# A change to a kernel

A Trainium2 kernel in raw Bass. Each change is traced through the code before it is run; then its result is given, and at the end why.

## The inputs

From the reference program:

~~~python
kernel_name = 'mk_macaron_d1_jaxref_r8_7475c8'
~~~

The reference program's inputs, by name, type and shape:

~~~text
L0_attn_x: float32 [2, 512, 256]
L0_attn_Wq: float32 [256, 128]
L0_attn_Wk: float32 [256, 128]
L0_attn_Wkg1: float32 [256, 16]
L0_attn_Wkg2: float32 [16, 128]
L0_attn_bkg2: float32 [128]
L0_attn_Wv: float32 [256, 256]
L0_attn_Wg: float32 [256, 256]
L0_attn_bg: float32 [256]
L0_attn_Wo: float32 [256, 256]
L0_attn_ln1_w: float32 [256]
L0_attn_ln2_w: float32 [256]
L0_attn_W1: float32 [256, 704]
L0_attn_W3: float32 [256, 704]
L0_attn_W2: float32 [704, 256]
L0_ffn_weight: float32 [256, 256]
L0_ffn_bias: float32 [256]
~~~

## The kernel

This version passes the check below. Parts that the changes do not touch are left out, as marked.

~~~python
from contextlib import ExitStack
import numpy as np
import concourse.bass as bass
from concourse import mybir
F32 = mybir.dt.float32
F32R = mybir.dt.float32r
BF16 = mybir.dt.bfloat16
I32 = mybir.dt.int32
ALU = mybir.AluOpType
ACT = mybir.ActivationFunctionType
AX = mybir.AxisListType
P = 128
B, L, D = 2, 512, 256
KC = D // P
NT = L // P
H = 16
KD = D // 2 // H
HD = D // H
RANK = 16
HID = 704
NH = 6
LAST = HID - (NH - 1) * P
OCT = P // H
QMAX = 127.0
ROUND = 12582912.0
EPS = 1e-5
NORMALIZER = 16.0
KSCALE = float(D // H) ** -0.5
STAGES = 3
VB = 10
AHEAD = 5
PIECES = [("v0", 256), ("v1", 256), ("k", 256), ("q", 256), ("g0", 256), ("g1", 256)]
FULL = HID - LAST
PIECES2 = [("o", 512), ("w1a", FULL), ("w3a", FULL), ("w1b", FULL), ("w3b", FULL), ("wl", 4 * LAST),
           ("w2a", 768), ("w2b", 768)]
PE_FIRST = ("ffn", "xnT", "v", "z", "k", "q", "g", "mean", "var", "wo", "up", "down")
def schedule():
    def pe(*stage):
        return ("pe", *stage)
    def split(*names):
        return [("split", p) for p in names]
    def halves(kind, *where):
        return [(kind, *where, 0), (kind, *where, 1)]
    s = [("consts",), ("quant", 1, 0, 0), ("xqT", 1, 0, 0), ("small",), ("wquant",), pe("ffn", 1, 0, 0),
         ("quant", 1, 0, 1), ("xqT", 1, 0, 1), pe("ffn", 1, 0, 1), *split("v0", "v1"),
         ("ffn", 1, 0, 0), ("reload", 0), ("reload", 1), ("moments", 0, 0), *split("k", "q"),
         ("ffn", 1, 0, 1), ("moments", 0, 1), ("gatew",), *split("g0", "g1", "o"),
         ("norm1", 0, 0), ("norm1", 0, 1),
         pe("xnT", 1, 0, 0), pe("xnT", 1, 0, 1), ("xnT", 1, 0, 0), ("xnT", 1, 0, 1), *split("w1a", "w3a"),
         pe("v", 0, 0), pe("k", 0), pe("z", 0), pe("v", 0, 1), pe("q", 0), pe("g", 0, 0), pe("g", 0, 1),
         ("v", 0, 0), *[("load", 0, d) for d in range(OCT)],
         ("quant", 1, 1, 0), ("quant", 1, 1, 1), ("k", 0), ("z", 0), ("decay", 0), ("v", 0, 1),
         *[("load", 0, d) for d in range(OCT, VB)],
         *[("kv", 0, d) for d in range(AHEAD)],
         ("g", 0, 0), ("g", 0, 1),
         ("xqT", 1, 1, 0), pe("ffn", 1, 1, 0), ("xqT", 1, 1, 1), pe("ffn", 1, 1, 1), ("xin", 0, 0), ("xin", 0, 1)]
    def total(b, d):
        s.append(("sum", b, d))
        n = b * HD + d + VB
        if n < 2 * HD:
            s.append(("load", *divmod(n, HD)))
# ... lines 62 to 111 left out
    s += [pe("mean", 1), pe("up", 0, 3), ("mean", 1), ("up", 0, 3), pe("var", 1), pe("down", 0, 1), ("var", 1),
          pe("up", 0, 4), pe("down", 0, 2), ("gate", 1), pe("down", 0, 3), pe("wo", 1, 0), pe("wo", 1, 1),
          ("up", 0, 4), pe("up", 0, 5), ("wo", 1, 0), ("wo", 1, 1), pe("down", 0, 4), ("up", 0, 5),
          ("norm2", 1, 0), ("norm2", 1, 1), pe("xnT", 2, 1, 0), pe("xnT", 2, 1, 1), pe("down", 0, 5),
          ("skip", 0, 0), ("skip", 0, 1),
          ("xnT", 2, 1, 0), ("xnT", 2, 1, 1), pe("up", 1, 0), ("down", 0, 0), ("quant", 2, 0, 0), ("xqT", 2, 0, 0),
          ("up", 1, 0), pe("ffn", 2, 0, 0), pe("up", 1, 1), ("down", 0, 1), ("up", 1, 1), ("quant", 2, 0, 1),
          ("xqT", 2, 0, 1), ("ffn", 2, 0, 0), ("skip", 1, 0), ("skip", 1, 1)]
    for n in range(2, NH):
        s += [pe("down", 1, n - 2), pe("up", 1, n), ("up", 1, n)]
        if n == 2:
            s += [pe("ffn", 2, 0, 1), ("ffn", 2, 0, 1)]
    s += [pe("down", 1, NH - 2), pe("down", 1, NH - 1),
          ("down", 1, 0), ("quant", 2, 1, 0), ("xqT", 2, 1, 0), ("down", 1, 1), pe("ffn", 2, 1, 0), ("quant", 2, 1, 1),
          ("xqT", 2, 1, 1), ("ffn", 2, 1, 0), pe("ffn", 2, 1, 1), ("ffn", 2, 1, 1)]
    return s
LAG = 2
SCHEDULE = schedule()
def nth(*stage):
    same = [s for s in SCHEDULE if s[0] == stage[0]]
    return same.index(stage) + 1
def bank_plan():
    uses, turn = [], 0
    def take(key, numbers):
        nonlocal turn
        uses.append((key, numbers[turn % len(numbers)]))
        turn += 1
    for s in SCHEDULE:
        if s[0] == "pe":
            s = s[1:]
        elif s[0] in PE_FIRST:
            continue
        kind = s[0]
        after = kind in ("mean", "var", "wo", "up") or kind in ("xqT", "ffn", "xnT") and s[1] == 2
        b = s[2] if kind in ("xqT", "ffn", "xnT") else s[1] if kind in (*PE_FIRST, "decay", "sum") else 0
        free = [4, 5, 6, 7] if kind == "up" and b and s[2] > 2 else [[6, 7], [4, 5]][b] if after else [[6, 7, 4, 5], [6, 7]][b]
        if kind == "wquant":
            take(("wqT",), free)
            take(("ws",), free)
# ... lines 151 to 153 left out
        elif kind in ("xqT", "ffn", "xnT", "v", "k", "mean", "var", "wo", "z", "g"):
# ... lines 155 to 175 left out
PLAN = bank_plan()
def macaron_block(nc, x, Wq, Wk, Wkg1, Wkg2, bkg2, Wv, Wg, bg, Wo, ln1_w, ln2_w, W1, W3, W2,
                  ffn_weight, ffn_bias, out):
    ctx = ExitStack()
    with ctx:
        def sb(name, shape, dt=F32):
            return ctx.enter_context(nc.sbuf_tensor(name, shape, dt))
        def sem(name):
            return ctx.enter_context(nc.semaphore(name))
        x_in = sb("x_in", [P, NT, D])
        x1 = sb("x1", [P, B, NT, D])
        xin = sb("xin", [P, B, NT, D])
        cen = sb("cen", [P, NT, D])
        nrm = sb("nrm", [P, NT, D])
        xq = sb("xq", [P, NT, D], BF16)
        xqT = sb("xqT", [P, KC, L], BF16)
        xT_hi = sb("xT_hi", [P, KC, L], F32R)
        xT_lo = sb("xT_lo", [P, KC, L], F32R)
# ... lines 194 to 210 left out
        W = {}
        for name, cols in PIECES + PIECES2 + [("gw", D)]:
            W[name] = (sb(f"{name}_hi", [P, cols], F32R), sb(f"{name}_lo", [P, cols], F32R))
        ident = sb("ident", [P, P])
        ident_bf = sb("ident_bf", [P, P], BF16)
        ones = sb("ones", [P, P])
        zeros = sb("zeros", [1, P], BF16)
        headmean = sb("headmean", [P, P])
        pick = sb("pick", [P, 2, 32])
        w_in = sb("w_in", [P, 2, D])
        wq_bf = sb("wq_bf", [P, 2, D], BF16)
        wqT = sb("wqT", [P, KC, D], BF16)
        wdiag = sb("wdiag", [P, 2, P])
        half_ws = sb("half_ws", [P, D])
# ... lines 225 to 229 left out
        bgc = sb("bgc", [P, 2])
        lnw = sb("lnw", [P, 2, KC])
        epsc = sb("epsc", [P, 1])
        wst = sb("wst", [P, 8])
        half_exp = sb("half_exp", [P, 2, 2])
        stats = sb("stats", [P, NT, 6])
        mv = sb("mv", [P, B, NT, 2])
        var = sb("var", [P, B, NT])
        amax = sb("amax", [P, B, NT])
        xs = sb("xs", [P, B, NT])
        inv = sb("inv", [P, B, NT])
        nvar = sb("nvar", [P, B, 2, 2, 2])
        nrs = sb("nrs", [P, B, 2, 2, 2])
# ... lines 243 to 245 left out
        bank = [ctx.enter_context(nc.psum_tensor(f"bank{i}", [P, L], F32)) for i in range(8)]
        filled = [sem(f"filled{i}") for i in range(8)]
        x_loaded = [sem(f"x_loaded{i}") for i in range(B)]
        centered = sem("centered")
        staged = [sem(f"staged{i}") for i in range(STAGES)]
        stage_hi = sem("stage_hi")
        stage_lo = sem("stage_lo")
        w_loaded = sem("w_loaded")
        small_loaded = sem("small_loaded")
        bias_loaded = sem("bias_loaded")
        kg_loaded = sem("kg_loaded")
        const_step = sem("const_step")
        wq_ready = sem("wq_ready")
        wqT_ready = sem("wqT_ready")
        diag_ready = sem("diag_ready")
        ws_ready = sem("ws_ready")
# ... lines 262 to 264 left out
        vector_step = sem("vector_step")
        scalar_step = sem("scalar_step")
        pool_step = sem("pool_step")
        matrices_ready = sem("matrices_ready")
        moments_ready = sem("moments_ready")
        xs_ready = sem("xs_ready")
        nvar_ready = sem("nvar_ready")
        nrs_ready = sem("nrs_ready")
# ... lines 273 to 276 left out
        graw_ready = sem("graw_ready")
        sg_ready = sem("sg_ready")
        xb_ready = sem("xb_ready")
        xq_ready = sem("xq_ready")
        xqT_ready = sem("xqT_ready")
# ... lines 282 to 296 left out
        qs_ready = sem("qs_ready")
        summed = sem("summed")
        o_ready = sem("o_ready")
# ... lines 300 to 360 left out
        def to_fill(eng, key):
            number, _, former = PLAN[key]
            if former:
                eng.wait_ge(*read_by(former))
            return bank[number], filled[number]
        def complete(eng, key):
            number, fills, _ = PLAN[key]
            eng.wait_ge(filled[number], fills)
            return bank[number]
        def former_hid_used(eng, i):
            b, n = divmod(i - 2, NH)
            if n < NH - 1:
                eng.wait_ge(h_lo_ready, (NH - 1) * b + n + 1)
            else:
                eng.wait_ge(last_lo_ready, b + 1)
# ... lines 376 to 401 left out
        ALLP = PIECES + PIECES2
        COLS = dict(ALLP)
        PIECE_NO = {name: i for i, (name, _) in enumerate(ALLP)}
        def piece_views(name, split, source):
            if name in ("v0", "v1", "g0", "g1"):
                return (split.rearrange("p (d h) -> p d h", h=H), source.rearrange("p (h d) -> p d h", d=HD))
            return split, source
        def piece_dma(eng, name):
            i = PIECE_NO[name]
            slot = i % STAGES
            if i >= STAGES:
                eng.wait_ge(stage_hi, i - STAGES + 1)
                eng.wait_ge(stage_lo, i - STAGES + 1)
            for col, src, parts in piece_source(name):
                dst = stage[parts, slot, col:col + int(np.prod(src.shape)) // (parts.stop - parts.start)]
                if len(src.shape) == 3 and name != "o":
                    dst = dst.rearrange("p (k n) -> p k n", k=src.shape[1])
                eng.dma_start(dst, src).then_inc(staged[slot], 16)
        def staged_count(name):
            i = PIECE_NO[name]
            return 16 * sum(len(piece_source(ALLP[j][0])) for j in range(i % STAGES, i + 1, STAGES))
        block = ctx.enter_context(nc.Block())
        @block.sync
        def _(sync):
# ... lines 426 to 430 left out
            for s in SCHEDULE:
# ... lines 432 to 434 left out
                        piece_dma(sync, ALLP[i][0])
                elif s[0] == "reload":
                    j = s[1]
                    sync.wait_ge(centered, j + 1)
                    sync.wait_ge(xb_ready, j + 1)
                    sync.dma_start(x_in[:, 2 * j:2 * j + 2, :],
                                   x[1, j * D:j * D + D, :].rearrange("(i p) c -> p i c", p=P)
                                   ).then_inc(x_loaded[j], 16)
                elif s[0] == "load":
                    _, b, d = s
# ... lines 445 to 460 left out
        def _(pool):
            pool.memset(ident[:, :], 0.0).then_inc(const_step, 1)
            pool.wait_ge(const_step, 1)
            pool.affine_select(out=ident[:, :], in_=ident[:, :], compare_op=ALU.not_equal, fill=1.0,
                               base=0, pattern=[[-1, P]], channel_multiplier=1).then_inc(const_step, 1)
            pool.memset(half_exp[:, :, :], -0.5).then_inc(const_step, 1)
            pool.memset(ones[:, :], 1.0).then_inc(const_step, 1)
            pool.memset(epsc[:, :], EPS).then_inc(const_step, 1)
            pool.memset(pick[:, :, :], 0.0).then_inc(const_step, 1)
            pool.memset(zeros[:, :], 0.0)
            pool.wait_ge(const_step, 6)
            pool.tensor_copy(ident_bf[:, :], ident[:, :]).then_inc(const_step, 1)
            pool.wait_ge(bias_loaded, 16)
            pool.tensor_scalar(half_bias[:, :], half_bias[:, :], 0.5, 0.0, ALU.mult, ALU.add).then_inc(const_step, 1)
            pool.wait_ge(const_step, 8)
            steps = 0
            def step():
                nonlocal steps
                steps += 1
                return steps
            for s in SCHEDULE:
# ... lines 482 to 491 left out
                elif s[0] == "quant":
# ... lines 493 to 495 left out
                    if st == 1:
                        pool.wait_ge(x_loaded[j], 16 * (b + 1))
                        pool.tensor_tensor(x1[:, b, tiles, :], x_in[:, tiles, :], bias, ALU.add).then_inc(xb_ready, 1)
                    else:
                        pool.wait_ge(x2_ready, 2 * b + j + 1)
                        pool.tensor_tensor(xin[:, b, tiles, :], x1[:, b, tiles, :], bias, ALU.add
                                           ).then_inc(x2b_ready, 1)
                elif s[:2] == ("pe", "ffn"):
                    _, _, st, b, j = s
                    tiles = slice(2 * j, 2 * j + 2)
                    pool.wait_ge(moments_ready, nth(*s[1:]))
                    pool.tensor_scalar(var[:, b, tiles], mv[:, b, tiles, 1], 1.0, EPS, ALU.mult, ALU.add
                                       ).then_inc(pool_step, 1)
                    pool.wait_ge(pool_step, step())
                    pool.tensor_tensor(var[:, b, tiles], var[:, b, tiles], half_exp[:, 0, :], ALU.pow
                                       ).then_inc(pool_step, 1)
                    pool.wait_ge(pool_step, step())
                    pool.tensor_tensor(xs[:, b, tiles], amax[:, b, tiles], var[:, b, tiles], ALU.mult
                                       ).then_inc(pool_step, 1)
                    pool.wait_ge(pool_step, step())
                    pool.tensor_scalar(xs[:, b, tiles], xs[:, b, tiles], 1.0 / QMAX, 1e-12, ALU.mult, ALU.max
                                       ).then_inc(xs_ready, 1)
                elif s[0] == "moments":
                    _, b, j = s
                    tiles = slice(2 * j, 2 * j + 2)
                    pool.wait_ge(nvar_ready, 2 * b + j + 1)
                    pool.tensor_tensor(nrs[:, b, j, :, :], nvar[:, b, j, :, :], half_exp[:, :, :], ALU.pow
                                       ).then_inc(nrs_ready, 1)
                    pool.wait_ge(nrs_ready, 2 * b + j + 1)
                    pool.tensor_tensor(nmr[:, b, tiles], mv[:, b, tiles, 0], nrs[:, b, j, 0, :], ALU.mult
                                       ).then_inc(pool_step, 1)
                    pool.wait_ge(pool_step, step())
                    pool.tensor_scalar(nmr[:, b, tiles], nmr[:, b, tiles], -1.0, 0.0, ALU.mult, ALU.add
                                       ).then_inc(nmr_ready, 1)
# ... lines 530 to 564 left out
        def _(act):
            act.dma_start(w_in[:, :, :], ffn_weight.rearrange("(j p) c -> p j c", p=P)).then_inc(w_loaded, 16)
            act.dma_start(half_bias[:, :], ffn_bias.unsqueeze(0).broadcast_to([P, D])).then_inc(bias_loaded, 16)
            steps = 0
            act.preload_act_table_set("natural_log_exp_and_others")
            for s in SCHEDULE:
                if s[0] == "split":
                    name = s[1]
                    i, cols = PIECE_NO[name], COLS[name]
                    slot = i % STAGES
                    act.wait_ge(staged[slot], staged_count(name))
                    out_view, in_view = piece_views(name, W[name][0][:, :], stage[:, slot, 0:cols])
                    act.activation(out_view, in_view, ACT.Copy).then_inc(stage_hi, 1)
                elif s[0] == "small":
                    act.dma_start(kg1[:, :, :], Wkg1.rearrange("(k p) n -> p k n", p=P)).then_inc(kg_loaded, 16)
# ... lines 580 to 585 left out
                        act.dma_start(bgc[:, t:t + 1], bg.rearrange("(h d) -> d h", d=HD)[t * OCT:t * OCT + OCT, :].unsqueeze(2),
                                       allow_slow_non_contiguous=True).then_inc(small_loaded, 16)
                elif s[0] == "wquant":
                    pb = complete(act, ("wqT",))
                    act.activation(wqT[:, :, :].rearrange("p k n -> p (k n)"), pb[:, 0:D].bitcast(BF16),
                                   ACT.Copy).then_inc(wqT_ready, 1)
                    pb = complete(act, ("ws",))
                    act.activation(half_ws[:, :], pb[:, 0:D], ACT.Copy, scale=0.5).then_inc(ws_ready, 1)
                elif s[0] == "gatew":
                    pb = complete(act, ("lowT",))
                    act.activation(kg1T[:, :, :].rearrange("p k n -> p (k n)"), pb[0:RANK, 0:D], ACT.Copy
                                   ).then_inc(kg1T_ready, 1)
                    pb = complete(act, ("low",))
                    act.activation(W["gw"][0][:, :], pb[:, 0:D], ACT.Copy).then_inc(gw_hi_ready, 1)
                elif s[0] == "xqT":
                    _, st, b, j = s
                    n = nth(*s)
                    pb = complete(act, s)
                    if n > 2:
                        complete(act, [q for q in SCHEDULE if q[0] == "ffn"][n - 3])
                    act.activation(xqT[:, :, j * D:j * D + D], pb[:, 0:D].bitcast(BF16).rearrange(
                        "p (k n) -> p k n", k=KC), ACT.Copy).then_inc(xqT_ready, 1)
                elif s[0] == "xin":
                    _, b, j = s
                    act.wait_ge(nmr_ready, 2 * b + j + 1)
                    for c in range(2):
                        i = 2 * j + c
                        act.activation(xin[:, b, i, :], x1[:, b, i, :], ACT.Identity, scale=nrs[:, b, j, 0, c:c + 1],
                                       bias=nmr[:, b, i:i + 1]).then_inc(xin_ready, 1)
                elif s[0] == "xnT":
                    _, st, b, j = s
# ... lines 617 to 713 left out
        def _(pe):
            def product3(dst, lhs, rhs, first, last):
                pe.matmul(dst, lhs[0], rhs[0], start=first, stop=False)
                pe.matmul(dst, lhs[0], rhs[1], start=False, stop=False)
                return pe.matmul(dst, lhs[1], rhs[0], start=False, stop=last)
            def project(key, pieces):
                pb, full = to_fill(pe, key)
                for k in range(KC):
                    mm = product3(pb[:, :], pieces[k], (xT_hi[:, k, :], xT_lo[:, k, :]), k == 0, k == KC - 1)
                mm.then_inc(full, 1)
            def both(name, a, b):
                return (W[name][0][:, a:b], W[name][1][:, a:b])
            pe.wait_ge(const_step, 7)
            for s in SCHEDULE:
                if s[0] == "pe":
                    s = s[1:]
                elif s[0] in PE_FIRST:
                    continue
                if s[0] == "wquant":
                    pe.wait_ge(wq_ready, 1)
                    pb, full = to_fill(pe, ("wqT",))
                    t = pb[:, 0:D].bitcast(BF16).rearrange("p (k n) -> p k n", k=KC)
                    for k in range(KC):
                        for j in range(2):
                            mm = pe.transpose(t[:, k, j * P:j * P + P], wq_bf[:, j, k * P:k * P + P], ident_bf[:, :])
                    mm.then_inc(full, 1)
                    pe.wait_ge(diag_ready, 2)
                    pb, full = to_fill(pe, ("ws",))
                    pe.matmul(pb[:, 0:D], ones[:, :], wdiag[:, :, :].rearrange("p j n -> p (j n)"),
                              start=True, stop=True).then_inc(full, 1)
                elif s[0] == "gatew":
# ... lines 745 to 751 left out
                    for k in range(KC):
                        mm = pe.matmul(pb[:, k * P:k * P + P], kg1T[:, k, :], kg2[:, :], start=True, stop=True)
                    mm.then_inc(full, 1)
                elif s[0] == "xqT":
                    _, st, b, j = s
                    pe.wait_ge(xq_ready, nth(*s))
                    pb, full = to_fill(pe, s)
                    t = pb[:, 0:D].bitcast(BF16).rearrange("p (k n) -> p k n", k=KC)
                    for c in range(2):
                        for k in range(KC):
                            mm = pe.transpose(t[:, k, c * P:c * P + P], xq[:, 2 * j + c, k * P:k * P + P],
                                              ident_bf[:, :])
                    mm.then_inc(full, 1)
                elif s[0] == "ffn":
                    _, st, b, j = s
                    pe.wait_ge(xqT_ready, nth("xqT", st, b, j))
                    pe.wait_ge(wqT_ready, 1)
                    pb, full = to_fill(pe, s)
                    for c in range(2):
# ... lines 771 to 800 left out
                elif s[0] == "sum":
# ... lines 802 to 804 left out
                    j, par = divmod(c, 2)
                    if n == 0:
                        pe.wait_ge(matrices_ready, 3)
                    if c == 0 and b:
                        pe.wait_ge(o_ready, 2 * (b - 1) + t + 1)
                    pe.wait_ge(qs_ready, n + 1)
                    pe.matmul(bank[4 + t][32 * j:32 * j + 32, :], pick[:, par, :], kv[:, n % VB, :],
                              start=(par == 0), stop=(par == 1), tile_position=(0, 32 * j)).then_inc(summed, 1)
# ... lines 813 to 879 left out
        def _(dve):
            steps = 0
            def step():
                nonlocal steps
                steps += 1
                return steps
            def moments(src, b, j):
                for c in range(2):
                    ins = dve.bn_stats(stats[:, 2 * j + c, :], src[:, 2 * j + c, :])
                ins.then_inc(vector_step, 1)
                dve.wait_ge(vector_step, step())
                for c in range(2):
                    ins = dve.bn_aggr(mv[:, b, 2 * j + c, :], stats[:, 2 * j + c, :])
                ins.then_inc(vector_step, 1)
                dve.wait_ge(vector_step, step())
            for s in SCHEDULE:
                if s[0] == "wquant":
                    dve.wait_ge(w_loaded, 16)
                    dve.tensor_reduce(wst[:, 0:2], w_in[:, :, :], AX.X, ALU.max, apply_absolute_value=True
                                      ).then_inc(vector_step, 1)
                    dve.wait_ge(vector_step, step())
                    dve.tensor_scalar(wst[:, 2:4], wst[:, 0:2], 1e-8, 1.0 / QMAX, ALU.max, ALU.mult
                                      ).then_inc(vector_step, 1)
                    dve.wait_ge(vector_step, step())
                    dve.reciprocal(wst[:, 4:6], wst[:, 2:4]).then_inc(vector_step, 1)
                    dve.wait_ge(vector_step, step())
                    for j in range(2):
                        ins = dve.tensor_scalar(w_in[:, j, :], w_in[:, j, :], wst[:, 4 + j:5 + j], ROUND,
                                                ALU.mult, ALU.add)
                    ins.then_inc(vector_step, 1)
                    dve.wait_ge(vector_step, step())
                    dve.tensor_scalar(wq_bf[:, :, :], w_in[:, :, :], ROUND, None, ALU.subtract).then_inc(wq_ready, 1)
                    dve.wait_ge(const_step, 2)
                    for j in range(2):
                        dve.tensor_scalar(wdiag[:, j, :], ident[:, :], wst[:, 2 + j:3 + j], None, ALU.mult
                                          ).then_inc(diag_ready, 1)
                elif s[0] == "gatew":
                    pb = complete(dve, ("low",))
                    dve.wait_ge(gw_hi_ready, 1)
                    dve.tensor_tensor(W["gw"][1][:, :], pb[:, 0:D], W["gw"][0][:, :].bitcast(F32), ALU.subtract
                                      ).then_inc(gw_lo_ready, 1)
                elif s[0] == "consts":
# ... lines 922 to 925 left out
                    dve.tensor_scalar(headmean[:, H:P].rearrange("p (m h) -> p m h", h=H),
                                      headmean[:, 0:H].unsqueeze(1).broadcast_to([P, OCT - 1, H]), 1.0 / HD, None,
                                      ALU.mult).then_inc(vector_step, 1)
                    dve.wait_ge(vector_step, step())
                    dve.tensor_copy(headmean[:, 0:H], headmean[:, H:2 * H]).then_inc(matrices_ready, 1)
                    for par in range(2):
                        dve.tensor_reduce(pick[:, par, par * H:par * H + H],
                                          ident[:, :].rearrange("p (h r) -> p h r", r=KD), AX.X, ALU.add
                                          ).then_inc(matrices_ready, 1)
                elif s[0] == "quant":
                    _, st, b, j = s
                    tiles = slice(2 * j, 2 * j + 2)
                    if st == 1:
                        dve.wait_ge(x_loaded[j], 16 * (b + 1))
                        src = x_in
                    else:
                        dve.wait_ge(x2_ready, 2 * b + j + 1)
                        src = x1[:, b, :, :]
                    moments(src, b, j)
                    for i in range(2 * j, 2 * j + 2):
                        ins = dve.tensor_scalar(cen[:, i, :], src[:, i, :], mv[:, b, i, 0:1], None, ALU.subtract)
                    ins.then_inc(centered, 1)
                    dve.wait_ge(centered, nth(*s))
                    dve.tensor_reduce(amax[:, b, tiles], cen[:, tiles, :], AX.X, ALU.max, apply_absolute_value=True
                                      ).then_inc(moments_ready, 1)
                    dve.wait_ge(moments_ready, nth(*s))
                    dve.reciprocal(inv[:, b, tiles], amax[:, b, tiles]).then_inc(vector_step, 1)
                    dve.wait_ge(vector_step, step())
                    dve.tensor_scalar(inv[:, b, tiles], inv[:, b, tiles], QMAX, EPS ** -0.5 * 1e12, ALU.mult, ALU.min
                                      ).then_inc(vector_step, 1)
                    dve.wait_ge(vector_step, step())
                    for i in range(2 * j, 2 * j + 2):
                        ins = dve.tensor_scalar(cen[:, i, :], cen[:, i, :], inv[:, b, i:i + 1], ROUND,
                                                ALU.mult, ALU.add)
                    ins.then_inc(vector_step, 1)
                    dve.wait_ge(vector_step, step())
                    dve.tensor_scalar(xq[:, tiles, :], cen[:, tiles, :], ROUND, None, ALU.subtract
                                      ).then_inc(xq_ready, 1)
                elif s[0] == "ffn":
                    _, st, b, j = s
                    pb = complete(dve, s)
                    dve.wait_ge(ws_ready, 1)
                    dve.wait_ge(xs_ready, nth(*s))
                    if st == 1 and b:
                        dve.wait_ge(x1_ready, j + 1)
# ... lines 971 to 990 left out
                elif s[0] == "moments":
                    _, b, j = s
                    tiles = slice(2 * j, 2 * j + 2)
                    dve.wait_ge(x1_ready, 2 * b + j + 1)
                    moments(x1[:, b, :, :], b, j)
                    dve.tensor_scalar(nvar[:, b, j, 0, :], mv[:, b, tiles, 1], EPS, None, ALU.add)
                    dve.tensor_scalar(nvar[:, b, j, 1, :], mv[:, b, tiles, 1], 1.0 + EPS, EPS * EPS,
                                      ALU.mult, ALU.add).then_inc(nvar_ready, 1)
                elif s[0] == "norm1":
                    _, b, j = s
                    dve.wait_ge(nrs_ready, 2 * b + j + 1)
                    for c in range(2):
                        i = 2 * j + c
# ... lines 1004 to 1094 left out
_INS = ['L0_attn_x', 'L0_attn_Wq', 'L0_attn_Wk', 'L0_attn_Wkg1', 'L0_attn_Wkg2', 'L0_attn_bkg2', 'L0_attn_Wv',
        'L0_attn_Wg', 'L0_attn_bg', 'L0_attn_Wo', 'L0_attn_ln1_w', 'L0_attn_ln2_w', 'L0_attn_W1', 'L0_attn_W3',
        'L0_attn_W2', 'L0_ffn_weight', 'L0_ffn_bias']
def kernel(**inputs):
# ... lines 1099 to 1102 left out
    for name in _INS:
        a = np.ascontiguousarray(inputs[name])
        arrays[name] = a
        args.append(nc.dram_tensor(name, a.shape, mybir.dt.from_np(a.dtype), kind="ExternalInput").ap())
    out = nc.dram_tensor("out", (B, L, D), F32, kind="ExternalOutput").ap()
# ... lines 1108 to 1111 left out
~~~

## The check

Each version is built for the chip and then run in the instruction-level simulator with its race detector on. The run must end, and the outputs must be finite and agree with the reference within bounds. A version can fail by a data race, a semaphore race, a deadlock, NaN or inf, wrong values, a read of memory that it has not written, or a refusal by the build. The simulator fills memory that was never written with NaN and refuses most reads of bytes that still belong to an earlier tile.

## Change 1, to the kernel above

~~~diff
--- before.py
+++ after.py
@@ -41,19 +41,21 @@
         return [("split", p) for p in names]
     def halves(kind, *where):
         return [(kind, *where, 0), (kind, *where, 1)]
-    s = [("consts",), ("quant", 1, 0, 0), ("xqT", 1, 0, 0), ("small",), ("wquant",), pe("ffn", 1, 0, 0),
-         ("quant", 1, 0, 1), ("xqT", 1, 0, 1), pe("ffn", 1, 0, 1), *split("v0", "v1"),
+    s = [("consts",), ("stats", 1, 0, 0), ("wquant",), ("stats", 1, 0, 1), ("quant", 1, 0, 0), ("xqT", 1, 0, 0),
+         ("xs", 1, 0, 0), ("small",), pe("ffn", 1, 0, 0),
+         ("quant", 1, 0, 1), ("xqT", 1, 0, 1), ("xs", 1, 0, 1), pe("ffn", 1, 0, 1), *split("v0", "v1"),
          ("ffn", 1, 0, 0), ("reload", 0), ("reload", 1), ("moments", 0, 0), *split("k", "q"),
          ("ffn", 1, 0, 1), ("moments", 0, 1), ("gatew",), *split("g0", "g1", "o"),
          ("norm1", 0, 0), ("norm1", 0, 1),
          pe("xnT", 1, 0, 0), pe("xnT", 1, 0, 1), ("xnT", 1, 0, 0), ("xnT", 1, 0, 1), *split("w1a", "w3a"),
          pe("v", 0, 0), pe("k", 0), pe("z", 0), pe("v", 0, 1), pe("q", 0), pe("g", 0, 0), pe("g", 0, 1),
          ("v", 0, 0), *[("load", 0, d) for d in range(OCT)],
-         ("quant", 1, 1, 0), ("quant", 1, 1, 1), ("k", 0), ("z", 0), ("decay", 0), ("v", 0, 1),
+         ("stats", 1, 1, 0), ("stats", 1, 1, 1), ("quant", 1, 1, 0), ("quant", 1, 1, 1),
+         ("xs", 1, 1, 0), ("xs", 1, 1, 1), ("k", 0), ("z", 0), ("decay", 0), ("v", 0, 1),
          *[("load", 0, d) for d in range(OCT, VB)],
          *[("kv", 0, d) for d in range(AHEAD)],
-         ("g", 0, 0), ("g", 0, 1),
-         ("xqT", 1, 1, 0), pe("ffn", 1, 1, 0), ("xqT", 1, 1, 1), pe("ffn", 1, 1, 1), ("xin", 0, 0), ("xin", 0, 1)]
+         ("xqT", 1, 1, 0), pe("ffn", 1, 1, 0), ("xqT", 1, 1, 1), pe("ffn", 1, 1, 1), ("g", 0, 0), ("g", 0, 1),
+         ("xin", 0, 0), ("xin", 0, 1)]
     def total(b, d):
         s.append(("sum", b, d))
         n = b * HD + d + VB
@@ -114,16 +116,15 @@
           ("up", 0, 4), pe("up", 0, 5), ("wo", 1, 0), ("wo", 1, 1), pe("down", 0, 4), ("up", 0, 5),
           ("norm2", 1, 0), ("norm2", 1, 1), pe("xnT", 2, 1, 0), pe("xnT", 2, 1, 1), pe("down", 0, 5),
           ("skip", 0, 0), ("skip", 0, 1),
-          ("xnT", 2, 1, 0), ("xnT", 2, 1, 1), pe("up", 1, 0), ("down", 0, 0), ("quant", 2, 0, 0), ("xqT", 2, 0, 0),
-          ("up", 1, 0), pe("ffn", 2, 0, 0), pe("up", 1, 1), ("down", 0, 1), ("up", 1, 1), ("quant", 2, 0, 1),
-          ("xqT", 2, 0, 1), ("ffn", 2, 0, 0), ("skip", 1, 0), ("skip", 1, 1)]
-    for n in range(2, NH):
-        s += [pe("down", 1, n - 2), pe("up", 1, n), ("up", 1, n)]
-        if n == 2:
-            s += [pe("ffn", 2, 0, 1), ("ffn", 2, 0, 1)]
-    s += [pe("down", 1, NH - 2), pe("down", 1, NH - 1),
-          ("down", 1, 0), ("quant", 2, 1, 0), ("xqT", 2, 1, 0), ("down", 1, 1), pe("ffn", 2, 1, 0), ("quant", 2, 1, 1),
-          ("xqT", 2, 1, 1), ("ffn", 2, 1, 0), pe("ffn", 2, 1, 1), ("ffn", 2, 1, 1)]
+          ("xnT", 2, 1, 0), ("xnT", 2, 1, 1), pe("up", 1, 0), ("down", 0, 0), ("down", 0, 1), ("up", 1, 0),
+          ("stats", 2, 0, 0), pe("up", 1, 1), ("up", 1, 1), ("stats", 2, 0, 1), ("quant", 2, 0, 0), ("xs", 2, 0, 0),
+          pe("down", 1, 0), pe("up", 1, 2), ("xqT", 2, 0, 0), ("up", 1, 2), ("quant", 2, 0, 1), ("xs", 2, 0, 1),
+          pe("ffn", 2, 0, 0), pe("down", 1, 1), pe("up", 1, 3), ("xqT", 2, 0, 1), ("up", 1, 3), ("ffn", 2, 0, 0),
+          pe("ffn", 2, 0, 1), pe("down", 1, 2), pe("up", 1, 4), ("up", 1, 4), ("skip", 1, 0), ("ffn", 2, 0, 1),
+          pe("down", 1, 3), pe("up", 1, 5), ("up", 1, 5), ("skip", 1, 1), pe("down", 1, 4), pe("down", 1, 5),
+          ("down", 1, 0), ("down", 1, 1), ("stats", 2, 1, 0), ("stats", 2, 1, 1), ("quant", 2, 1, 0), ("xs", 2, 1, 0),
+          ("xqT", 2, 1, 0), ("quant", 2, 1, 1), ("xs", 2, 1, 1), pe("ffn", 2, 1, 0), ("xqT", 2, 1, 1),
+          ("ffn", 2, 1, 0), pe("ffn", 2, 1, 1), ("ffn", 2, 1, 1)]
     return s
 LAG = 2
 SCHEDULE = schedule()
@@ -144,7 +145,7 @@
         kind = s[0]
         after = kind in ("mean", "var", "wo", "up") or kind in ("xqT", "ffn", "xnT") and s[1] == 2
         b = s[2] if kind in ("xqT", "ffn", "xnT") else s[1] if kind in (*PE_FIRST, "decay", "sum") else 0
-        free = [4, 5, 6, 7] if kind == "up" and b and s[2] > 2 else [[6, 7], [4, 5]][b] if after else [[6, 7, 4, 5], [6, 7]][b]
+        free = [4, 5, 6, 7] if kind == "up" and b else [0, 1] if kind in ("xqT", "ffn") and s[1:3] == (2, 0) else [[6, 7], [4, 5]][b] if after else [[6, 7, 4, 5], [6, 7]][b]
         if kind == "wquant":
             take(("wqT",), free)
             take(("ws",), free)
@@ -187,7 +188,6 @@
         xin = sb("xin", [P, B, NT, D])
         cen = sb("cen", [P, NT, D])
         nrm = sb("nrm", [P, NT, D])
-        xq = sb("xq", [P, NT, D], BF16)
         xqT = sb("xqT", [P, KC, L], BF16)
         xT_hi = sb("xT_hi", [P, KC, L], F32R)
         xT_lo = sb("xT_lo", [P, KC, L], F32R)
@@ -212,13 +212,11 @@
         for name, cols in PIECES + PIECES2 + [("gw", D)]:
             W[name] = (sb(f"{name}_hi", [P, cols], F32R), sb(f"{name}_lo", [P, cols], F32R))
         ident = sb("ident", [P, P])
-        ident_bf = sb("ident_bf", [P, P], BF16)
         ones = sb("ones", [P, P])
         zeros = sb("zeros", [1, P], BF16)
         headmean = sb("headmean", [P, P])
         pick = sb("pick", [P, 2, 32])
         w_in = sb("w_in", [P, 2, D])
-        wq_bf = sb("wq_bf", [P, 2, D], BF16)
         wqT = sb("wqT", [P, KC, D], BF16)
         wdiag = sb("wdiag", [P, 2, P])
         half_ws = sb("half_ws", [P, D])
@@ -230,8 +228,9 @@
         bgc = sb("bgc", [P, 2])
         lnw = sb("lnw", [P, 2, KC])
         epsc = sb("epsc", [P, 1])
+        rounder = sb("rounder", [P, 2])
         wst = sb("wst", [P, 8])
-        half_exp = sb("half_exp", [P, 2, 2])
+        half_exp = sb("half_exp", [P, 1, 2])
         stats = sb("stats", [P, NT, 6])
         mv = sb("mv", [P, B, NT, 2])
         var = sb("var", [P, B, NT])
@@ -247,6 +246,8 @@
         filled = [sem(f"filled{i}") for i in range(8)]
         x_loaded = [sem(f"x_loaded{i}") for i in range(B)]
         centered = sem("centered")
+        amax_ready = sem("amax_ready")
+        rstd_ready = sem("rstd_ready")
         staged = [sem(f"staged{i}") for i in range(STAGES)]
         stage_hi = sem("stage_hi")
         stage_lo = sem("stage_lo")
@@ -255,6 +256,7 @@
         bias_loaded = sem("bias_loaded")
         kg_loaded = sem("kg_loaded")
         const_step = sem("const_step")
+        wscale_ready = sem("wscale_ready")
         wq_ready = sem("wq_ready")
         wqT_ready = sem("wqT_ready")
         diag_ready = sem("diag_ready")
@@ -435,7 +437,7 @@
                         piece_dma(sync, ALLP[i][0])
                 elif s[0] == "reload":
                     j = s[1]
-                    sync.wait_ge(centered, j + 1)
+                    sync.wait_ge(centered, 2 * j + 2)
                     sync.wait_ge(xb_ready, j + 1)
                     sync.dma_start(x_in[:, 2 * j:2 * j + 2, :],
                                    x[1, j * D:j * D + D, :].rearrange("(i p) c -> p i c", p=P)
@@ -468,8 +470,8 @@
             pool.memset(epsc[:, :], EPS).then_inc(const_step, 1)
             pool.memset(pick[:, :, :], 0.0).then_inc(const_step, 1)
             pool.memset(zeros[:, :], 0.0)
-            pool.wait_ge(const_step, 6)
-            pool.tensor_copy(ident_bf[:, :], ident[:, :]).then_inc(const_step, 1)
+            pool.memset(rounder[:, 0:1], ROUND)
+            pool.memset(rounder[:, 1:2], -ROUND).then_inc(const_step, 1)
             pool.wait_ge(bias_loaded, 16)
             pool.tensor_scalar(half_bias[:, :], half_bias[:, :], 0.5, 0.0, ALU.mult, ALU.add).then_inc(const_step, 1)
             pool.wait_ge(const_step, 8)
@@ -500,16 +502,20 @@
                         pool.wait_ge(x2_ready, 2 * b + j + 1)
                         pool.tensor_tensor(xin[:, b, tiles, :], x1[:, b, tiles, :], bias, ALU.add
                                            ).then_inc(x2b_ready, 1)
-                elif s[:2] == ("pe", "ffn"):
-                    _, _, st, b, j = s
+                elif s[0] == "xs":
+                    _, st, b, j = s
                     tiles = slice(2 * j, 2 * j + 2)
-                    pool.wait_ge(moments_ready, nth(*s[1:]))
-                    pool.tensor_scalar(var[:, b, tiles], mv[:, b, tiles, 1], 1.0, EPS, ALU.mult, ALU.add
-                                       ).then_inc(pool_step, 1)
-                    pool.wait_ge(pool_step, step())
-                    pool.tensor_tensor(var[:, b, tiles], var[:, b, tiles], half_exp[:, 0, :], ALU.pow
-                                       ).then_inc(pool_step, 1)
-                    pool.wait_ge(pool_step, step())
+                    if st == 1:
+                        pool.wait_ge(rstd_ready, 2 * b + j + 1)
+                        pool.wait_ge(amax_ready, nth("quant", *s[1:]))
+                    else:
+                        pool.wait_ge(amax_ready, nth("quant", *s[1:]))
+                        pool.tensor_scalar(var[:, b, tiles], mv[:, b, tiles, 1], 1.0, EPS, ALU.mult, ALU.add
+                                           ).then_inc(pool_step, 1)
+                        pool.wait_ge(pool_step, step())
+                        pool.tensor_tensor(var[:, b, tiles], var[:, b, tiles], half_exp[:, 0, :], ALU.pow
+                                           ).then_inc(pool_step, 1)
+                        pool.wait_ge(pool_step, step())
                     pool.tensor_tensor(xs[:, b, tiles], amax[:, b, tiles], var[:, b, tiles], ALU.mult
                                        ).then_inc(pool_step, 1)
                     pool.wait_ge(pool_step, step())
@@ -518,9 +524,6 @@
                 elif s[0] == "moments":
                     _, b, j = s
                     tiles = slice(2 * j, 2 * j + 2)
-                    pool.wait_ge(nvar_ready, 2 * b + j + 1)
-                    pool.tensor_tensor(nrs[:, b, j, :, :], nvar[:, b, j, :, :], half_exp[:, :, :], ALU.pow
-                                       ).then_inc(nrs_ready, 1)
                     pool.wait_ge(nrs_ready, 2 * b + j + 1)
                     pool.tensor_tensor(nmr[:, b, tiles], mv[:, b, tiles, 0], nrs[:, b, j, 0, :], ALU.mult
                                        ).then_inc(pool_step, 1)
@@ -567,6 +570,7 @@
             act.dma_start(half_bias[:, :], ffn_bias.unsqueeze(0).broadcast_to([P, D])).then_inc(bias_loaded, 16)
             steps = 0
             act.preload_act_table_set("natural_log_exp_and_others")
+            act.wait_ge(const_step, 7)
             for s in SCHEDULE:
                 if s[0] == "split":
                     name = s[1]
@@ -586,9 +590,16 @@
                         act.dma_start(bgc[:, t:t + 1], bg.rearrange("(h d) -> d h", d=HD)[t * OCT:t * OCT + OCT, :].unsqueeze(2),
                                        allow_slow_non_contiguous=True).then_inc(small_loaded, 16)
                 elif s[0] == "wquant":
+                    act.wait_ge(wscale_ready, 1)
+                    for j in range(2):
+                        act.activation(w_in[:, j, :], w_in[:, j, :], ACT.Identity, scale=wst[:, 4 + j:5 + j],
+                                       bias=rounder[:, 0:1]).then_inc(wq_ready, 1)
+                    for j in range(2):
+                        act.activation(wdiag[:, j, :], ident[:, :], ACT.Copy, scale=wst[:, 2 + j:3 + j]
+                                       ).then_inc(diag_ready, 1)
                     pb = complete(act, ("wqT",))
-                    act.activation(wqT[:, :, :].rearrange("p k n -> p (k n)"), pb[:, 0:D].bitcast(BF16),
-                                   ACT.Copy).then_inc(wqT_ready, 1)
+                    act.activation(wqT[:, :, :].rearrange("p k n -> p (k n)"), pb[:, :], ACT.Identity,
+                                   bias=rounder[:, 1:2]).then_inc(wqT_ready, 1)
                     pb = complete(act, ("ws",))
                     act.activation(half_ws[:, :], pb[:, 0:D], ACT.Copy, scale=0.5).then_inc(ws_ready, 1)
                 elif s[0] == "gatew":
@@ -597,14 +608,36 @@
                                    ).then_inc(kg1T_ready, 1)
                     pb = complete(act, ("low",))
                     act.activation(W["gw"][0][:, :], pb[:, 0:D], ACT.Copy).then_inc(gw_hi_ready, 1)
+                elif s[0] == "stats":
+                    _, st, b, j = s
+                    src = x_in if st == 1 else x1[:, b, :, :]
+                    act.wait_ge(moments_ready, nth(*s))
+                    for i in range(2 * j, 2 * j + 2):
+                        act.activation(cen[:, i, :], src[:, i, :], ACT.Identity, scale=-1.0, bias=mv[:, b, i, 0:1]
+                                       ).then_inc(centered, 1)
+                elif s[0] == "xs" and s[1] == 1:
+                    _, st, b, j = s
+                    tiles = slice(2 * j, 2 * j + 2)
+                    act.activation(var[:, b, tiles], mv[:, b, tiles, 1], ACT.Ln, bias=epsc[:, :]
+                                   ).then_inc(scalar_step, 1)
+                    steps += 1
+                    act.wait_ge(scalar_step, steps)
+                    act.activation(var[:, b, tiles], var[:, b, tiles], ACT.Exp, scale=-0.5).then_inc(rstd_ready, 1)
+                elif s[0] == "moments":
+                    _, b, j = s
+                    act.wait_ge(nvar_ready, 2 * b + j + 1)
+                    act.activation(nrs[:, b, j, :, :], nvar[:, b, j, :, :], ACT.Ln).then_inc(scalar_step, 1)
+                    steps += 1
+                    act.wait_ge(scalar_step, steps)
+                    act.activation(nrs[:, b, j, :, :], nrs[:, b, j, :, :], ACT.Exp, scale=-0.5).then_inc(nrs_ready, 1)
                 elif s[0] == "xqT":
                     _, st, b, j = s
                     n = nth(*s)
                     pb = complete(act, s)
                     if n > 2:
                         complete(act, [q for q in SCHEDULE if q[0] == "ffn"][n - 3])
-                    act.activation(xqT[:, :, j * D:j * D + D], pb[:, 0:D].bitcast(BF16).rearrange(
-                        "p (k n) -> p k n", k=KC), ACT.Copy).then_inc(xqT_ready, 1)
+                    act.activation(xqT[:, :, j * D:j * D + D], pb[:, :].rearrange("p (k n) -> p k n", k=KC),
+                                   ACT.Identity, bias=rounder[:, 1:2]).then_inc(xqT_ready, 1)
                 elif s[0] == "xin":
                     _, b, j = s
                     act.wait_ge(nmr_ready, 2 * b + j + 1)
@@ -730,12 +763,12 @@
                 elif s[0] in PE_FIRST:
                     continue
                 if s[0] == "wquant":
-                    pe.wait_ge(wq_ready, 1)
+                    pe.wait_ge(wq_ready, 2)
                     pb, full = to_fill(pe, ("wqT",))
-                    t = pb[:, 0:D].bitcast(BF16).rearrange("p (k n) -> p k n", k=KC)
+                    t = pb[:, :].rearrange("p (k n) -> p k n", k=KC)
                     for k in range(KC):
                         for j in range(2):
-                            mm = pe.transpose(t[:, k, j * P:j * P + P], wq_bf[:, j, k * P:k * P + P], ident_bf[:, :])
+                            mm = pe.transpose(t[:, k, j * P:j * P + P], w_in[:, j, k * P:k * P + P], ident[:, :])
                     mm.then_inc(full, 1)
                     pe.wait_ge(diag_ready, 2)
                     pb, full = to_fill(pe, ("ws",))
@@ -756,11 +789,11 @@
                     _, st, b, j = s
                     pe.wait_ge(xq_ready, nth(*s))
                     pb, full = to_fill(pe, s)
-                    t = pb[:, 0:D].bitcast(BF16).rearrange("p (k n) -> p k n", k=KC)
+                    t = pb[:, :].rearrange("p (k n) -> p k n", k=KC)
                     for c in range(2):
                         for k in range(KC):
-                            mm = pe.transpose(t[:, k, c * P:c * P + P], xq[:, 2 * j + c, k * P:k * P + P],
-                                              ident_bf[:, :])
+                            mm = pe.transpose(t[:, k, c * P:c * P + P], cen[:, 2 * j + c, k * P:k * P + P],
+                                              ident[:, :])
                     mm.then_inc(full, 1)
                 elif s[0] == "ffn":
                     _, st, b, j = s
@@ -883,15 +916,14 @@
                 nonlocal steps
                 steps += 1
                 return steps
-            def moments(src, b, j):
+            def moments(src, b, j, done):
                 for c in range(2):
                     ins = dve.bn_stats(stats[:, 2 * j + c, :], src[:, 2 * j + c, :])
                 ins.then_inc(vector_step, 1)
                 dve.wait_ge(vector_step, step())
                 for c in range(2):
                     ins = dve.bn_aggr(mv[:, b, 2 * j + c, :], stats[:, 2 * j + c, :])
-                ins.then_inc(vector_step, 1)
-                dve.wait_ge(vector_step, step())
+                ins.then_inc(done, 1)
             for s in SCHEDULE:
                 if s[0] == "wquant":
                     dve.wait_ge(w_loaded, 16)
@@ -901,18 +933,7 @@
                     dve.tensor_scalar(wst[:, 2:4], wst[:, 0:2], 1e-8, 1.0 / QMAX, ALU.max, ALU.mult
                                       ).then_inc(vector_step, 1)
                     dve.wait_ge(vector_step, step())
-                    dve.reciprocal(wst[:, 4:6], wst[:, 2:4]).then_inc(vector_step, 1)
-                    dve.wait_ge(vector_step, step())
-                    for j in range(2):
-                        ins = dve.tensor_scalar(w_in[:, j, :], w_in[:, j, :], wst[:, 4 + j:5 + j], ROUND,
-                                                ALU.mult, ALU.add)
-                    ins.then_inc(vector_step, 1)
-                    dve.wait_ge(vector_step, step())
-                    dve.tensor_scalar(wq_bf[:, :, :], w_in[:, :, :], ROUND, None, ALU.subtract).then_inc(wq_ready, 1)
-                    dve.wait_ge(const_step, 2)
-                    for j in range(2):
-                        dve.tensor_scalar(wdiag[:, j, :], ident[:, :], wst[:, 2 + j:3 + j], None, ALU.mult
-                                          ).then_inc(diag_ready, 1)
+                    dve.reciprocal(wst[:, 4:6], wst[:, 2:4]).then_inc(wscale_ready, 1)
                 elif s[0] == "gatew":
                     pb = complete(dve, ("low",))
                     dve.wait_ge(gw_hi_ready, 1)
@@ -932,35 +953,29 @@
                         dve.tensor_reduce(pick[:, par, par * H:par * H + H],
                                           ident[:, :].rearrange("p (h r) -> p h r", r=KD), AX.X, ALU.add
                                           ).then_inc(matrices_ready, 1)
-                elif s[0] == "quant":
-                    _, st, b, j = s
-                    tiles = slice(2 * j, 2 * j + 2)
+                elif s[0] == "stats":
+                    _, st, b, j = s
                     if st == 1:
                         dve.wait_ge(x_loaded[j], 16 * (b + 1))
-                        src = x_in
                     else:
                         dve.wait_ge(x2_ready, 2 * b + j + 1)
-                        src = x1[:, b, :, :]
-                    moments(src, b, j)
-                    for i in range(2 * j, 2 * j + 2):
-                        ins = dve.tensor_scalar(cen[:, i, :], src[:, i, :], mv[:, b, i, 0:1], None, ALU.subtract)
-                    ins.then_inc(centered, 1)
-                    dve.wait_ge(centered, nth(*s))
+                    moments(x_in if st == 1 else x1[:, b, :, :], b, j, moments_ready)
+                elif s[0] == "quant":
+                    _, st, b, j = s
+                    tiles = slice(2 * j, 2 * j + 2)
+                    dve.wait_ge(centered, 2 * nth(*s))
                     dve.tensor_reduce(amax[:, b, tiles], cen[:, tiles, :], AX.X, ALU.max, apply_absolute_value=True
-                                      ).then_inc(moments_ready, 1)
-                    dve.wait_ge(moments_ready, nth(*s))
+                                      ).then_inc(amax_ready, 1)
+                    dve.wait_ge(amax_ready, nth(*s))
                     dve.reciprocal(inv[:, b, tiles], amax[:, b, tiles]).then_inc(vector_step, 1)
                     dve.wait_ge(vector_step, step())
-                    dve.tensor_scalar(inv[:, b, tiles], inv[:, b, tiles], QMAX, EPS ** -0.5 * 1e12, ALU.mult, ALU.min
+                    dve.tensor_scalar(inv[:, b, tiles], inv[:, b, tiles], -QMAX, -EPS ** -0.5 * 1e12, ALU.mult, ALU.max
                                       ).then_inc(vector_step, 1)
                     dve.wait_ge(vector_step, step())
                     for i in range(2 * j, 2 * j + 2):
                         ins = dve.tensor_scalar(cen[:, i, :], cen[:, i, :], inv[:, b, i:i + 1], ROUND,
                                                 ALU.mult, ALU.add)
-                    ins.then_inc(vector_step, 1)
-                    dve.wait_ge(vector_step, step())
-                    dve.tensor_scalar(xq[:, tiles, :], cen[:, tiles, :], ROUND, None, ALU.subtract
-                                      ).then_inc(xq_ready, 1)
+                    ins.then_inc(xq_ready, 1)
                 elif s[0] == "ffn":
                     _, st, b, j = s
                     pb = complete(dve, s)
@@ -992,7 +1007,8 @@
                     _, b, j = s
                     tiles = slice(2 * j, 2 * j + 2)
                     dve.wait_ge(x1_ready, 2 * b + j + 1)
-                    moments(x1[:, b, :, :], b, j)
+                    moments(x1[:, b, :, :], b, j, vector_step)
+                    dve.wait_ge(vector_step, step())
                     dve.tensor_scalar(nvar[:, b, j, 0, :], mv[:, b, tiles, 1], EPS, None, ALU.add)
                     dve.tensor_scalar(nvar[:, b, j, 1, :], mv[:, b, tiles, 1], 1.0 + EPS, EPS * EPS,
                                       ALU.mult, ALU.add).then_inc(nvar_ready, 1)
~~~

### Trace

1. Hunks in order.
 - schedule(): "stats" and "xs" stages are added; "wquant" goes ahead of xqT(1,0,0); xqT/ffn (1,1,*) go ahead of g(0,*); the tail is reordered.
 - bank_plan: xqT/ffn (2,0,*) use banks [0,1]; every up(1,n) uses [4,5,6,7].
 - xq, ident_bf and wq_bf are dropped; rounder [P,2] is added; half_exp becomes [P,1,2]; semaphores amax_ready, rstd_ready and wscale_ready are added.
 - sync reload: `centered` threshold 2j+2.
 - Pool: rounder memsets replace the ident_bf copy; an xs branch; pow removed from moments.
 - ACT: wait const_step 7; weight rounding, wdiag, centering, Ln/Exp; xqT subtracts ROUND.
 - PE: fp32 transposes of w_in and cen.
 - DVE: moments(done), stats and quant split, sign of inv flipped.

2. const_step. Increments: ident 1, affine_select 2, half_exp 3, ones 4, epsc 5, pick 6, `rounder[:, 1:2]` 7, half_bias 8. PE and ACT wait for 7, Pool for 8. `rounder[:, 0:1]` and zeros carry no increment. Each Q7 core takes its share of instructions in turn, and by the Trainium skill (GPSIMD Engine Reference) an instruction completes only when all eight cores are done, so 7 covers them. The ACT wait follows its two DMA issues, so bias_loaded cannot be starved by it.

3. Weight path. DVE writes wst[:,4:6] with `.then_inc(wscale_ready, 1)`; its read of w_in finished before that. ACT then writes w_in in place, wq_ready 1 and 2, and PE waits for 2. wdiag reads ident (const_step 7) and wst[:,2:4], which DVE waited on before the reciprocal; PE waits diag_ready 2. ACT blocks on wqT only after issuing both inputs that PE needs. The removed DVE wait on const_step 2 guarded the ident read that moved to ACT. The waits of "consts" on DVE are partly left out (schedule position unchanged).

4. Numbers. w*scale+ROUND and cen*inv+ROUND sit near 1.5·2^23, so they are exact integers in fp32. Transposes write the input dtype, and bias `-ROUND` gives integers of magnitude at most 127, exact in BF16. cen is now mean−x; inv is max(−127/amax, −big), so the product has the old sign. At amax=0, −inf is clamped to −big. The transposed data is 2·256 fp32 = 2048 bytes, exactly one bank.

5. Does the new lifetime of cen race? cen has no batch dimension, and PE now reads it. ACT stats(1,1,0) rewrites cen[:,0:2]. In ACT order xqT(1,0,0) comes earlier and executes `complete(act, s)`, a wait on the PE transposes of those tiles. The same holds for (2,0,*) after xqT(1,1,*), and for (2,1,*) after xqT(2,0,*). DVE's in-place write precedes via xq_ready. That orders every rewrite.

6. centered counts two per stats. Stats and quant share the order (1,0,0),(1,0,1),(1,1,0),(1,1,1),(2,0,0),(2,0,1),(2,1,0),(2,1,1). Quant 1 waits for 2, quant 5 for 10, quant 8 for 16. Reload j=0 waits 2 and j=1 waits 4, both after ACT's last x_in read of that half; xb_ready covers Pool.

7. mv and var. moments(0,0) on DVE overwrites mv[:,0,0:2] after x1_ready. That follows ffn(1,0,0), which waits xs_ready, which follows rstd_ready, so ACT's reads are over. For st 2 Pool writes var after its own waited read of stage 1. amax and xs follow the same chain. nvar→nrs: ACT waits nvar_ready, waits scalar_step between Ln and Exp, then raises nrs_ready for Pool and norm1. half_exp's remaining printed use is [:,0,:], legal with the new shape.

8. Step counters. DVE stats: one vector_step increment and one step(), with moments_ready raised by bn_aggr. DVE moments: two increments, two steps. Quant: two and two. Pool xs st 1: one and one; st 2: three and three. Pool moments: one and one. ACT adds one step for each scalar_step increment.

9. Tail order. PE: up12, xqT200, ffn200, down11, up13, xqT201, ffn201. ACT: xqT200, up12, xqT201, up13. DVE: quant200, up12, quant201, up13, ffn200. Could xqT201 need ffn200's bank? That would close a cycle through ACT up13 if DVE's up13 needs ACT. With an even number of takes per up (the W1 and W3 products fill 512 columns each), xqT201 shares parity with xqT200, whose reader is earlier on ACT. The take lines for up are left out, so this stays conditional. With two takes per up, up13 reuses up12's banks and is issued after up12 is consumed.

10. Banks 0 and 1 for (2,0,*). xqT200 on PE waits xq_ready, raised by DVE after its down(0,0) and down(0,1) stages, so any accumulators of batch 0 there are consumed in DVE order if DVE does that reading. The down branch, read_by and the fill counts are left out; no printed line contradicts the choice.

11. xqT(1,1,0) ahead of g(0,0). Could it need the bank of an unread g? Its list is [6,7]. Turns: wqT 6, ws 7, xqT100 4, ffn100 5, xqT101 6, ffn101 7; then gatew, xnT, v, k, z, q, g and decay, whose exact take counts are left out. If g01 held the chosen bank and ACT were g's reader, ACT xqT110 would wait for PE, and PE for an ACT stage behind it. If q takes no turn, g lands on 4 and 5, and nothing blocks. The printed lines do not decide it.

12. ffn against xqT reuse: n=3 waits ffn(1,0,0), n=5 ffn(1,1,0), n=7 ffn(2,0,0), each issued earlier on PE. xs order equals ffn order, so xs_ready thresholds hold. The last four stages alternate banks 4 and 5, and xqT211 waits only ACT's read for xqT210.

13. Operands. Scale and bias pointers are [P,1] SBUF columns; Ln and Exp are in the preloaded set; Pool touches no PSUM. SBUF shrinks by about 3 KiB per partition.

14. Weighing. The printed dataflow closes throughout. The riskiest new access is ACT's rewrite of cen under PE reads, closed by `pb = complete(act, s)` in xqT. The residual danger is a wait cycle through the hidden bank assignment of steps 9 and 11, which no printed line establishes. The forecast is a pass.

Verdict before the run: it passes the check (chance of passing: 66 in 100).

### Result

The version failed with a data race.

~~~text
PsumBankConflict: PSUM bank conflict (core 0): PE WRITE(bank4) and the earlier Activation READ(bank4) both use PSUM bank 4, partitions 0-31, and nothing orders them: the earlier instruction is Activation instruction #62 and engine PE is only synchronized with Activation instructions through #61.
Prior Instruction I-597 : ACT Activation wait:S[filled4]>=4 out=[dt.float32@gs_set:[[2048, 128], [1, 512]]] in=[dt.float32@bank4_set:[[512, 128], [1, 512]], dt.float32@bgc_set:[[2, 128], [1, 1]], 1, 0] func=ActivationFunctionType.Identity  update:S[graw_ready]++1
Current Instruction I-950 :  PE Matmult wait:S[qs_ready]>=1 out=[dt.float32@bank4_set:[[512, 32], [1, 512]]] in=[dt.float32@kv_set:[[5120, 128], [1, 512]], dt.float32@pick_set:[[64, 128], [1, 32]]] start_tensor_calc=True stop_tensor_calc=False tile_size=(128, 32) tile_position=(0, 0)  update:S[summed]++1
~~~

## Trying a fix

PE's first "sum" matmul writes `bank[4 + t]`, bank 4, with `start=(par == 0)`. ACT instruction #62, which raises graw_ready and takes its bias from bgc, is a batch-0 "g" stage still reading that bank; PE is ordered only through ACT #61. A "sum" does not use `to_fill`: in batch 0 it waits for matrices_ready and qs_ready, not for the bank's reader. Formerly ACT ran g(0,0) and g(0,1) before xqT(1,1,0) and xqT(1,1,1), and `pe.wait_ge(xqT_ready, ...)` in the ffn stages carried those reads to PE. The schedule line that puts g after xqT removed that cover. The repair can make PE wait for both g reads: graw_ready 2, likely one increment per g stage. Placed at `n == 0`, it covers banks 4 and 5 and keeps the new stage order.

~~~diff
--- before.py
+++ after.py
@@ -839,4 +839,5 @@
                     if n == 0:
                         pe.wait_ge(matrices_ready, 3)
+                        pe.wait_ge(graw_ready, 2)
                     if c == 0 and b:
                         pe.wait_ge(o_ready, 2 * (b - 1) + t + 1)
~~~

Both g reads precede the wait, and any batch-1 increment of graw_ready comes later on ACT, so it is ordered after the counted two. PE has issued the g projections and the (1,1) ffn stages before the sums, so ACT should reach both g stages without needing a sum. The risks are a different increment count in the left-out g branch, and a second conflict on banks 0 and 1 or the reordered tail that this fault hid. Chance of passing: 75 in 100.

The patched version passed the check.

The pass confirms that ordering PE's first sum after ACT's g reads is enough; the patched version was not run on a chip. The patch cures the fault and keeps the new schedule. That graw_ready rises once per g stage, and that #62 is one, rests on left-out lines. The wait for 2 at `n == 0` orders even the first sum after both g reads. If g(0,t) sits in bank `4 + t`, which the printed lines do not show, a wait for `t + 1` at each `c == 0` would order each bank only after its own reader.

## Why change 1 failed

The deciding rule is in the message: nothing orders the two accesses. The Trainium skill (PSUM) says that a TensorE write and a ScalarE read on one bank and quadrant at the same time collide, with an error and wrong read data. A read that comes late would find g overwritten. The kernel can therefore go wrong on a chip if timing brings the two together or puts the write first.

Before the change the protection was a side effect of ACT's stage order, not a wait made for that bank.

The trace in hindsight. No step visited the `sum` branch, although its matmul into `bank[4 + t]` is printed. Step 11 came closest. It asked of xqT(1,1,0) "Could it need the bank of an unread g?", a deadlock question, and reasoned that, if q takes no turn, g "lands on 4 and 5". It did not ask who else writes 4 and 5.

Step 1 listed "xqT/ffn (1,1,*) go ahead of g(0,*)". The next question was which PE wait had covered g's readers. The `if c == 0 and b:` guard shows that the wait for o_ready is skipped in batch 0.

Step 10 checked banks 0 and 1 only. "The printed dataflow closes throughout" in step 14 was false: the waits of the `sum` branch did not order its write to bank 4 after ACT's read. Step 14 also named the wrong dangers: the riskiest access was not the rewrite of `cen`, and the residual danger was a lost order on bank 4, not a wait cycle. The wait cycles of steps 9 and 11 were left conditional, and the run of the patched version met neither.

To carry over. When a schedule change moves one engine's stage past another, check every reuse of memory that has no wait of its own for the last reader, such as a write to a hard-coded PSUM bank that bypasses `to_fill`. Find which wait had covered the previous reader, and whether the new order still implies it.
